# A change to a kernel

A Trainium2 kernel in raw Bass. Each change is traced through the code before it is run; then its result is given, and at the end why.

## The inputs

From the reference program:

~~~python
kernel_name = 'mk_hybrid_d2_jaxref_r8_23c0ad'
~~~

The reference program's inputs, by name, type and shape:

~~~text
L0_attn_a_x: float32 [16, 256, 128]
L0_attn_a_Wq: float32 [128, 1024]
L0_attn_a_Wk: float32 [128, 1024]
L0_attn_a_Wv: float32 [128, 1024]
L0_attn_a_Wo: float32 [1024, 128]
L0_attn_a_bo: float32 [128]
L0_attn_b_W_kqv: float32 [128, 384]
L0_attn_b_m: float32 [16, 1, 1]
L0_ffn_gate_w: float32 [128, 8]
L0_ffn_w1: float32 [8, 128, 512]
L0_ffn_w2: float32 [8, 512, 128]
L1_attn_a_Wqa: float32 [128, 64]
L1_attn_a_Wqb: float32 [64, 128]
L1_attn_a_Wkva: float32 [128, 32]
L1_attn_a_Wkvb: float32 [32, 64]
L1_attn_a_Wout: float32 [128, 128]
L1_attn_a_bout: float32 [128]
L1_attn_b_Wa: float32 [128, 128]
L1_attn_b_Wx: float32 [128, 128]
L1_attn_b_ba: float32 [128]
L1_attn_b_bx: float32 [128]
L1_attn_b_Lam: float32 [128]
L1_ffn_g_info: float32 [12, 2, 128]
L1_ffn_W_qkv: float32 [128, 384]
L1_ffn_W_proj: float32 [128, 128]
L1_ffn_b_proj: float32 [128]
~~~

## The kernel

This version passes the check below. Parts that the changes do not touch are left out, as marked.

~~~python
from contextlib import ExitStack
import concourse.bass as bass
from concourse import mybir
F32 = mybir.dt.float32
BF16 = mybir.dt.bfloat16
I32 = mybir.dt.int32
ALU = mybir.AluOpType
ACT = mybir.ActivationFunctionType
AX = mybir.AxisListType
P = 128
NB = 16
S = 256
NT = S // P
TILES = NB * NT
C = 128
H = 16
EPS = 1e-5
BIG = 1e30
D8 = C // H
# ... lines 20 to 23 left out
        self.sem, self.batch = sem, batch
        self.base, self.k, self.turn = 0, 0, None
    def add(self, n=1):
# ... lines 27 to 32 left out
        self.base, self.k, self.turn = self.base + self.k, 0, turn
    def leave(self, turns):
        assert self.k == 2 * self.batch, (self.sem, self.k, 2 * self.batch)
        self.base, self.k, self.turn = self.base + turns * self.k, 0, None
def wait(eng, sem, value):
    if isinstance(value, int) and value <= 0:
        return
    eng.wait_ge(sem, value)
def batches(eng, tallies, step, units=NB):
    step(-1, 1, True, False, False)
    step(0, 0, True, True, False)
    turns = (units - 2) // 2
# ... lines 45 to 53 left out
class Chain:
    def __init__(self, eng, sem, batch=0, settled=None):
        self.eng, self.t, self.settled = eng, Tally(sem, batch), settled
    def done(self, ins):
        ins.then_inc(self.t.sem, 1)
        self.eng.wait_ge(self.t.sem, self.t.add())
        if self.settled is not None:
            self.eng.sem_inc(self.settled, 1)
# ... lines 62 to 65 left out
def load(nc, K, loads):
    with ExitStack() as ctx:
# ... lines 68 to 70 left out
        own = nc.alloc_semaphore(name="pool_own")
# ... lines 72 to 76 left out
        turned = K.Mb[0][0:16].bitcast(BF16)
# ... lines 78 to 80 left out
        def _(sp):
            for n in range(parts):
                tiles = slice(n * TILES // parts, (n + 1) * TILES // parts)
# ... lines 84 to 140 left out
def norm_stats(K, s, split=False):
    me, ve, mo, vo = (K.moments[:, :, i] for i in (1, 2, 4, 5))
    def on_vector(dve):
        own = s["stat_dve"]
        dve.tensor_tensor(K.mean[:], me, mo, ALU.add).then_inc(own, 1)
        dve.tensor_tensor(K.spread[:], me, mo, ALU.subtract).then_inc(own, 1)
        dve.tensor_tensor(K.var[:], ve, vo, ALU.add).then_inc(own, 1)
        dve.wait_ge(own, 3)
        dve.tensor_scalar(K.mean[:], K.mean[:], 0.5, None, ALU.mult).then_inc(own, 1)
        dve.scalar_tensor_tensor(K.spread[:], K.spread[:], 0.25, K.spread[:], ALU.mult, ALU.mult).then_inc(own, 1)
        dve.tensor_scalar(K.var[:], K.var[:], 1.0 / C, EPS, ALU.mult, ALU.add).then_inc(own, 1)
        dve.wait_ge(own, 6)
        dve.tensor_tensor(K.var[:], K.var[:], K.spread[:], ALU.add).then_inc(s["var_ready"], 1)
        if not split:
            finish(dve)
    def finish(dve):
        own = s["stat_dve"]
        dve.wait_ge(s["rstd_ready"], 1)
        dve.reciprocal(K.rstd[:], K.rstd[:]).then_inc(own, 1)
        dve.wait_ge(own, 7)
        dve.scalar_tensor_tensor(K.shift[:], K.mean[:], -1.0, K.rstd[:], ALU.mult, ALU.mult).then_inc(s["norm_ready"], 1)
    def on_scalar(act):
        act.wait_ge(s["var_ready"], 1)
        act.activation(K.rstd[:], K.var[:], ACT.Sqrt).then_inc(s["rstd_ready"], 1)
    return ((on_vector, finish) if split else on_vector), on_scalar
# ... lines 166 to 170 left out
PAIRS = H // 2
# ... lines 172 to 228 left out
def narrow_attention(nc, K, kind, name, W):
# ... lines 230 to 233 left out
    REG, RH = K.REG, K.REG * H
# ... lines 235 to 239 left out
    with ExitStack() as ctx:
        ctx.enter_context(nc.cleanup_on_exit())
        def sb(n, shape, dt=F32):
            return ctx.enter_context(nc.sbuf_tensor(f"{name}_{n}", shape, dt))
# ... lines 244 to 253 left out
        shifted, spread = [s["shifted0"], s["shifted1"]], [s["spread0"], s["spread1"]]
        w = sb("w", [P, 4 if kind == "rope" else 2, C])
        xn = sb("xn", [P, 2, NT, C])
        xnt = sb("xnt", [P, 2, S])
# ... lines 258 to 278 left out
        if kind == "group":
# ... lines 280 to 282 left out
            negmax, sums, rsum = sb("negmax", [RH, 1]), sb("sums", [RH, 1]), sb("rsum", [RH, 1])
# ... lines 284 to 286 left out
        (stat_dve, finish_dve), stat_act = norm_stats(K, s, split=True)
        block = ctx.enter_context(nc.Block(name))
        fill, count = {}, [0, 0]
# ... lines 290 to 306 left out
        def _(sp):
# ... lines 308 to 323 left out
            for what, i, b in walk("sp"):
                par, turn = b % 2, b // 2
# ... lines 326 to 363 left out
        def _(pe):
# ... lines 365 to 384 left out
            for what, i, b in walk("pe"):
# ... lines 386 to 407 left out
                elif what == "max":
                    if i == 0:
                        if b == 0:
                            pe.wait_ge(s["rows"], ROWS_LANDED)
                            pe.wait_ge(s["weights"], 1)
                            wait(pe, s["set_act"], {"slope": 1, "group": 1, "rope": 2}[kind])
                        pe.wait_ge(landed[b % 2], LANDED * (b // 2 + 1))
                    wait(pe, s["maxed"], PAIRS * b + i)
# ... lines 416 to 431 left out
                elif what == "score":
                    if i == 0:
                        pe.wait_ge(spread[b % 2], 32 * (b // 2 + 1))
                    wait(pe, s["exps"], PAIRS * b + i)
# ... lines 436 to 450 left out
                elif what == "value":
                    if i == 0:
                        pe.wait_ge(drained[fill["v", b][0]], fill["v", b][1])
                    wait(pe, s["taken"], 2 * (b - 1) + i // 2 + 1)
# ... lines 455 to 471 left out
                elif what == "turnmax":
                    pe.wait_ge(s["split"], b + 1)
# ... lines 474 to 506 left out
        def _(act):
            stat_act(act)
            if kind == "slope":
                act.wait_ge(s["set_pe"], 1)
                act.activation(slope_rows[:], Tp[0:96, 0, :].bitcast(BF16)[:, 0:S], ACT.Copy).then_inc(s["set_act"], 1)
            if kind == "group":
                act.wait_ge(s["set_pe"], 1)
                act.activation(mask_rows[:], Tp[:, 0, :].bitcast(BF16)[:, 0:P], ACT.Copy).then_inc(s["set_act"], 1)
            if kind == "rope":
                act.wait_ge(s["set_pe"], 1)
                act.activation(wa[:], Tp[0:96, 0, 0:C], ACT.Copy).then_inc(s["set_act"], 1)
                act.wait_ge(s["set_pe"], 3)
                act.activation(angles[:].rearrange("p v s -> p (v s)"), Sp[:, 1, :], ACT.Copy).then_inc(s["set_act"], 1)
            act.wait_ge(s["norm_ready"], 1)
            for what, i, b in walk("act"):
                if what == "xn":
                    for t in range(NT):
                        tile = b * NT + t
                        ins = act.activation(xn[:, b % 2, t, :], K.X[:, tile, :], ACT.Identity, bias=K.shift[:, tile:tile + 1],
                                             scale=K.rstd[:, tile:tile + 1])
                    ins.then_inc(s["xn"], 1)
                elif what == "norm":
                    m, filling = fill["norm", b]
                    act.wait_ge(full[m], filling)
                    act.activation(xnt[:, b % 2, :], Mb[m][:, 0:S], ACT.Copy).then_inc(drained[m], 1)
                elif what == "qk":
                    m, filling = fill["qk", b]
                    act.wait_ge(full[m], filling)
                    wait(act, s["part"], 3 * (b - 1))
                    act.activation(qk[:, b % 2].rearrange("p a s -> p (a s)"), Mb[m][:], ACT.Copy).then_inc(drained[m], 1)
                elif what == "v":
                    m, filling = fill["v", b]
                    act.wait_ge(full[m], filling)
                    act.activation(va[:, b % KEEP, :, 0:HK, 0:D8],
                                   Mb[m][:, 0:NT * HK * D8].rearrange("p (t h d) -> p t h d", t=NT, d=D8), ACT.Copy).then_inc(drained[m], 1)
                elif what == "score":
                    act.wait_ge(s["scored"], PAIRS * b + i + 1)
                    wait(act, s["valued"], (PAIRS * b + i - AHEAD) // 2 + 1)
                    keys = S + P if causal else 2 * S
                    act.activation(pr[:, i % AHEAD, :, 0:keys], Tp[:, :, 0:keys], ACT.Exp).then_inc(s["exps"], 1)
                elif what == "take":
                    act.wait_ge(s["valued"], QUADS * b + 2 * i + 2)
                    act.activation(ot[:, i, :], Ob[i][:], ACT.Copy).then_inc(s["taken"], 1)
                elif what == "attn":
# ... lines 551 to 556 left out
                    act.activation(att_t[:, b % 2, first:S], Mb[m][:, first:S], ACT.Copy).then_inc(drained[m], 1)
# ... lines 558 to 561 left out
                elif what == "reg_turn":
                    m, filling = fill["reg_turn", b]
                    act.wait_ge(full[m], filling)
                    act.activation(pxt[:], Mb[m][:, 0:NT * RH], ACT.Copy).then_inc(drained[m], 1)
        @block.vector
        def _(dve):
            own = Chain(dve, s["dve_own"])
            stat_dve(dve)
            if kind == "slope":
# ... lines 571 to 574 left out
                ins.then_inc(s["weights"], 1)
            if kind == "group":
                for z, at in enumerate((W["q_at"], W["k_at"])):
                    dve.tensor_copy(w[:, z, :].rearrange("p (d z j) -> p d z j", d=D8, z=2),
                                    W["qk"][:, at:at + C].rearrange("p (j z d) -> p d z j", z=2, d=D8)).then_inc(s["dve_own"], 1)
                    own.t.add()
                own.done(dve.tensor_reduce(own16[:], K.ident[:].rearrange("p (d h) -> p h d", d=D8), AX.X, ALU.add))
                dve.tensor_copy(own_perm[:].rearrange("p (j z q) -> p z j q", z=2, q=REG),
                                own16[:].rearrange("p (z j) -> p z j", z=2).unsqueeze(3).to_broadcast([P, 2, PAIRS, REG])
                                ).then_inc(s["weights"], 1)
            if kind == "rope":
# ... lines 586 to 597 left out
                dve.tensor_copy(wv[:], Sp[:, 0, 32:64]).then_inc(s["weights"], 1)
            finish_dve(dve)
            def moments_of(b):
                for t in range(NT):
                    tile = b * NT + t
                    dve.bn_stats(K.moments[:, tile, :], K.X[:, tile, :]).then_inc(s["stats"], 1)
            for what, i, b in walk("dve"):
# ... lines 605 to 609 left out
                if what == "max":
                    dve.wait_ge(s["maxima"], PAIRS * b + i + 1)
                    if i == 0:
                        wait(dve, s["split"], b - 1)
# ... lines 614 to 619 left out
                elif what == "qk":
                    if b == 0:
                        dve.wait_ge(s["set_act"], 2)
                    wait(dve, s["summed"], b)
                    dve.tensor_tensor(by_cos[:], bank[:].rearrange("p (a s) -> p a s", a=2),
                                      angles[:, 0, :].unsqueeze(1).to_broadcast([P, 2, S]), ALU.mult).then_inc(drained[m], 1)
                elif what == "swapped":
                    dve.tensor_tensor(by_sin[:], bank[:].rearrange("p (a s) -> p a s", a=2),
                                      angles[:, 1, :].unsqueeze(1).to_broadcast([P, 2, S]), ALU.mult).then_inc(drained[m], 1)
                elif what == "turnmax":
                    wait(dve, shifted[b % 2], 16 * (b // 2))
                    dve.tensor_copy(rows[:, b % 2, :], bank[0:48].bitcast(BF16)[:, 0:S]).then_inc(drained[m], 1)
                elif what in ("turn0", "turn1"):
# ... lines 633 to 635 left out
                    dve.tensor_tensor(att[:, b % 2, :, 64 * k:64 * k + 64].rearrange("p t (h d) -> p t h d", d=D8), o[:, :, :, 0:D8],
                                      rc[:, k].unsqueeze(3).to_broadcast([P, NT, H // 2, D8]), ALU.mult).then_inc(drained[m], 1)
# ... lines 638 to 643 left out
                elif what == "attn" and kind == "group":
                    dve.wait_ge(s["reg_own"], 4 * b + 4)
                    dve.scalar_tensor_tensor(att_t[:, b % 2, 0:REG], bank[:, 0:REG], 0.5, reg[:, b % KEEP, :],
                                             ALU.mult, ALU.add).then_inc(s["reg_out"], 1)
                elif what == "project":
                    dve.wait_ge(s["biased"], b + 1)
                    x = K.X[:, NT * b:NT * b + NT, :]
# ... lines 651 to 653 left out
                elif what == "reg_scores":
                    dve.tensor_reduce(negmax[:], bank[0:RH, 0:S], AX.X, ALU.max, negate=True).then_inc(s["reg_own"], 1)
                elif what == "reg_sums":
                    dve.wait_ge(drained[fill["reg_scores", b][0]], fill["reg_scores", b][1])
                    dve.tensor_reduce(sums[:], px[:], AX.X, ALU.add).then_inc(s["reg_own"], 1)
                    dve.wait_ge(s["reg_own"], 4 * b + 2)
                    dve.reciprocal(rsum[:], sums[:]).then_inc(s["reg_own"], 1)
                    dve.wait_ge(s["reg_own"], 4 * b + 3)
                    dve.tensor_scalar(pxn[:], px[:], rsum[:], 0.5, ALU.mult, ALU.mult).then_inc(s["reg_probs"], 1)
                elif what == "reg_value":
                    dve.tensor_tensor(rblk[:], bank[:, 0:RH], K.own_head[:], ALU.mult).then_inc(drained[m], 1)
                    dve.wait_ge(drained[m], filling)
                    dve.tensor_reduce(reg[:, b % KEEP, :], rblk[:].rearrange("p (h q) -> p q h", q=REG), AX.X,
                                      ALU.add).then_inc(s["reg_own"], 1)
            dve.wait_ge(s["stats"], TILES)
        @block.gpsimd
        def _(pool):
            own = Chain(pool, s["pool_own"])
            if kind == "slope":
                m = K.slopes[:].rearrange("p (j z) -> p z j", z=2).unsqueeze(1).to_broadcast([P, NT, 2, PAIRS])
                pos = K.position[:].unsqueeze(2).unsqueeze(2).to_broadcast([P, NT, 2, PAIRS])
                for row in (0, 3):
                    own.done(pool.tensor_copy(slope[:], m))
                    if row == 3:
                        own.done(pool.tensor_tensor(slope[:], slope[:], pos, ALU.mult))
                        own.done(pool.tensor_scalar(slope[:], slope[:], -1.0, None, ALU.mult))
# ... lines 680 to 687 left out
            if kind == "rope":
                for v, table in enumerate((K.cos, K.sin)):
                    for z in range(2):
                        ins = pool.tensor_copy(angle_cols[:, :, v, 4 * z:4 * z + 4, :],
                                               table[:, :, 80 * z + 64:80 * z + 68].unsqueeze(3).to_broadcast([P, NT, 4, H]))
# ... lines 693 to 695 left out
            for what, i, b in walk("pool"):
                if what == "split":
# ... lines 698 to 702 left out
                        pool.wait_ge(drained[fill["turnmax", b - 2][0]], fill["turnmax", b - 2][1])
                    low = mx[:, b % 2, :, 0:NT, :]
                    to = [cols[:, b % 2, :, j].rearrange("p t z j -> p z t j") for j in range(3)]
                    own.done(pool.tensor_copy(to[0], low))
                    own.done(pool.tensor_tensor(mrest[:], low, to[0], ALU.subtract))
                    own.done(pool.tensor_copy(to[1], mrest[:]))
                    pool.tensor_tensor(to[2], mrest[:], to[1], ALU.subtract).then_inc(s["split"], 1)
                elif what == "parts":
                    if kind == "rope":
                        pool.wait_ge(drained[fill["swapped", b][0]], fill["swapped", b][1])
                        pool.wait_ge(drained[fill["qk", b][0]], fill["qk", b][1])
                        pool.tensor_tensor(qk[:, b % 2], by_cos[:], by_sin[:], ALU.add).then_inc(s["summed"], 1)
                        pool.wait_ge(s["summed"], b + 1)
                    else:
                        pool.wait_ge(drained[fill["qk", b][0]], fill["qk", b][1])
                    wait(pool, parted[b % 2], 96 * (b // 2))
                    pool.tensor_copy(parts[:, b % 2, 0], qk[:, b % 2]).then_inc(s["part"], 1)
                    pool.wait_ge(s["part"], 3 * b + 1)
                    own.done(pool.tensor_tensor(rest[:], qk[:, b % 2], parts[:, b % 2, 0], ALU.subtract))
                    pool.tensor_copy(parts[:, b % 2, 1], rest[:]).then_inc(s["part"], 1)
                    pool.wait_ge(s["part"], 3 * b + 2)
                    pool.tensor_tensor(parts[:, b % 2, 2], rest[:], parts[:, b % 2, 1], ALU.subtract).then_inc(s["part"], 1)
                elif what == "reg_v":
                    pool.wait_ge(drained[fill["v", b][0]], fill["v", b][1])
                    pool.tensor_copy(vplain[:].rearrange("p t (h d) -> p t h d", d=D8), va[:, b % KEEP, :, :, 0:D8]).then_inc(s["reg_v"], 1)
                elif what == "reg_q":
                    if b == 0:
                        pool.wait_ge(s["weights"], 1)
                    pool.tensor_tensor(qblk[:, b % 2].rearrange("p (h q) -> p h q", q=REG),
                                       qk[:, b % 2, 0, 0:REG].unsqueeze(1).to_broadcast([P, H, REG]),
                                       own_perm[:].rearrange("p (h q) -> p h q", q=REG), ALU.mult).then_inc(s["reg_q"], 1)
                elif what == "bias":
                    pool.wait_ge(s["xn"], b + 1)
                    x = K.X[:, NT * b:NT * b + NT, :]
                    pool.tensor_tensor(x, x, W["bias"].unsqueeze(1).to_broadcast([P, NT, C]), ALU.add).then_inc(s["biased"], 1)
def groups(nc, K, name, W):
    REG = K.REG
    with ExitStack() as ctx:
        ctx.enter_context(nc.cleanup_on_exit())
# ... lines 742 to 855 stand in the diff
            but_registers(first_q[:], first[:], 1.0)
            but_registers(first_k[:], first[:], 0.0)
# ... lines 858 to 900 stand in the diff
            dve.wait_ge(s["mm"], 1)
            own.done(dve.tensor_reduce(two[:], banks[4][0:2, 0:P], AX.X, ALU.max))
            dve.tensor_scalar(diag[:], K.ident[0:2, 0:2], two[:], None, ALU.mult).then_inc(s["spread"], 1)
            dve.wait_ge(s["all"], 1)
            own.done(dve.tensor_copy(both[:], banks[5][:, 0:2]))
            own.done(dve.tensor_tensor(span[:], both[:, 0:1], both[:, 1:2], ALU.add))
            own.done(dve.reciprocal(span[:], span[:]))
            own.done(dve.tensor_scalar(sim[:], sim[:], both[:, 0:1], span[:], ALU.add, ALU.mult))
            own.done(dve.tensor_scalar(first[:], sim[:], 0.9, None, ALU.is_gt))
            dve.tensor_scalar(second[:], first[:], -1.0, 1.0, ALU.mult, ALU.add).then_inc(s["pos"], 1)
            dve.wait_ge(s["pos"], 3)
            own.done(dve.tensor_scalar(K.mask[:, 0, :], first_q[:], -BIG, None, ALU.mult))
            own.done(dve.tensor_scalar(K.mask[:, 1, :], first_q[:], BIG, -BIG, ALU.mult, ALU.add))
            own.done(dve.tensor_copy(K.mask[:, 2, :], second_k[:]))
            own.done(dve.tensor_copy(K.mask[:, 3, :], first_k[:]))
E8 = 8
CAP = 2 * S // E8
HID = 512
HC = HID // P
def route(nc, K, name, W):
    with ExitStack() as ctx:
        ctx.enter_context(nc.cleanup_on_exit())
        def sb(n, shape, dt=F32):
            return ctx.enter_context(nc.sbuf_tensor(f"{name}_r_{n}", shape, dt))
        s = {n: nc.alloc_semaphore(name=f"{name}_r_{n}") for n in (
            "stat_dve", "var_ready", "rstd_ready", "norm_ready", "xn", "turned", "xnt", "logits", "copied",
            "less_max", "exps", "probs", "by_expert", "own", "slots", "by_token")}
        xn, xnt = sb("xn", [P, 2, NT, C]), sb("xnt", [P, 2, S])
        logit = sb("logit", [P, NT, NB, E8])
        greatest, total, inv = sb("greatest", [P, NT * NB]), sb("total", [P, NT * NB]), sb("inv", [P, NT * NB])
        work = [sb("work0", [P, S]), sb("work1", [P, S])]
        top, taken, place = sb("top", [P, 8]), sb("taken", [P, S]), sb("place", [P, S])
        zeros = sb("zeros", [P, S])
        stat_dve, stat_act = norm_stats(K, s)
        block = ctx.enter_context(nc.Block(name + "_r"))
        banks = K.banks
        turns = NB // 2
        @block.scalar
        def _(act):
            stat_act(act)
            act.wait_ge(s["norm_ready"], 1)
            def normed(n, par):
                for t in range(NT):
                    tile = bass.ds(n * NT + t, 1)
                    ins = act.activation(xn[:, par, t, :], K.X[:, tile, :].rearrange("p a c -> p (a c)"), ACT.Identity,
                                         bias=K.shift[:, tile], scale=K.rstd[:, tile])
                ins.then_inc(s["xn"], 1)
            def batch(n, par, count, more=True):
                act.wait_ge(s["turned"], count)
                act.activation(xnt[:, par, :], banks[par][:, 0:S], ACT.Copy).then_inc(s["xnt"], 1)
                if more:
                    normed(n + 2, par)
            normed(0, 0)
            normed(1, 1)
            with act.Fori(0, turns - 1) as i:
                batch(i * 2, 0, i * 2 + 1)
                batch(i * 2 + 1, 1, i * 2 + 2)
            batch(NB - 2, 0, NB - 1, False)
            batch(NB - 1, 1, NB, False)
# ... lines 960 to 962 left out
        def _(pe):
            def turn(par, count):
                pe.wait_ge(s["xn"], count)
                wait(pe, s["xnt"], count - 2)
                for t in range(NT):
                    ins = pe.transpose(banks[par][:, t * P:(t + 1) * P], xn[:, par, t, :], K.ident[:])
                ins.then_inc(s["turned"], 1)
            def batch(par, count, more=True):
                if more:
                    turn(1 - par, count + 1)
                pe.wait_ge(s["xnt"], count)
                wait(pe, s["copied"], count - 2)
                for t in range(NT):
                    ins = pe.matmul(banks[2 + par][:, t * E8:(t + 1) * E8], xnt[:, par, t * P:(t + 1) * P], W["gate"],
                                    start=True, stop=True)
                ins.then_inc(s["logits"], 1)
            turn(0, 1)
            batch(0, 1)
            batch(1, 2)
            with pe.Fori(1, turns - 1) as i:
                batch(0, i * 2 + 1)
                batch(1, i * 2 + 2)
            batch(0, NB - 1)
            batch(1, NB, False)
            pe.wait_ge(s["probs"], 1)
            for t in range(NT):
                ins = pe.transpose(banks[4][:, t * P:(t + 1) * P], K.prob[:, t].rearrange("p b e -> p (b e)"), K.ident[:])
            ins.then_inc(s["by_expert"], 1)
            pe.wait_ge(s["slots"], 1)
            for t in range(NT):
                ins = pe.transpose(banks[5][:, t * P:(t + 1) * P], place[:, t * P:(t + 1) * P], K.ident[:])
            ins.then_inc(s["by_token"], 1)
        @block.vector
        def _(dve):
            stat_dve(dve)
            def batch(n, par, count):
                dve.wait_ge(s["logits"], count)
                dve.tensor_copy(logit[:, :, bass.ds(n, 1), :], banks[2 + par][:, 0:NT * E8].rearrange(
                    "p (t a e) -> p t a e", a=1, e=E8)).then_inc(s["copied"], 1)
# ... lines 1002 to 1009 left out
            dve.wait_ge(s["copied"], NB)
# ... lines 1011 to 1017 left out
            dve.tensor_tensor(prob, prob, inv[:].unsqueeze(2).to_broadcast([P, NT * NB, E8]), ALU.mult).then_inc(s["probs"], 1)
# ... lines 1019 to 1048 left out
def experts(nc, K, name, W):
    U = 2
    UNITS = NB // U
    with ExitStack() as outer:
        outer.enter_context(nc.cleanup_on_exit())
        K.prob = outer.enter_context(nc.sbuf_tensor(f"{name}_prob", [P, NT, NB, E8], F32))
        K.slot = outer.enter_context(nc.sbuf_tensor(f"{name}_slot", [P, NT, NB, E8], F32))
        route(nc, K, name, W)
        ctx = outer
        def sb(n, shape, dt=F32):
            return ctx.enter_context(nc.sbuf_tensor(f"{name}_{n}", shape, dt))
# ... lines 1060 to 1064 left out
        xn = sb("xn", [P, 2, U, NT, C])
# ... lines 1066 to 1071 left out
        count_i, count = sb("count_i", [P, CAP], I32), sb("count", [P, CAP])
# ... lines 1073 to 1082 left out
        def _(pe):
# ... lines 1084 to 1087 left out
            def step(n, par, do_a, do_b, do_e):
                nxt = 1 - par
                for what, i in expert_schedule(do_a, do_b, do_e):
                    b, filling = bank_of(fill, what, i)
                    if b is not None:
                        bank = Mb[b]
                        wait(pe, drained[b], fill[b].value(1))
# ... lines 1095 to 1109 left out
                    elif what == "up":
# ... lines 1111 to 1113 left out
                        wait(pe, s["gelu"], up_t.add() - 2)
# ... lines 1115 to 1118 left out
                    elif what == "down":
                        if i % 4 == 0:
                            wait(pe, s["kept"], down_t.add() - 2)
# ... lines 1122 to 1137 left out
        def _(act):
# ... lines 1139 to 1141 left out
            def step(n, par, do_a, do_b, do_e):
                nxt = 1 - par
                for what, i in expert_schedule(do_a, do_b, do_e):
# ... lines 1145 to 1151 left out
                    elif what == "gather":
                        act.wait_ge(full[b], filling)
                        act.activation(xi[:, nxt, :, i, :], Mb[b][:].rearrange("p (e l) -> p e l", l=CAP),
                                       ACT.Copy).then_inc(drained[b], 1)
                    elif what == "up":
                        act.wait_ge(s["up"], up_t.add())
                        wait(act, s["down"], down_t.add() - 2)
# ... lines 1159 to 1161 left out
        def _(dve):
# ... lines 1163 to 1165 left out
            def step(n, par, do_a, do_b, do_e):
                nxt = 1 - par
                for what, i in expert_schedule(do_a, do_b, do_e):
# ... lines 1169 to 1184 left out
                    elif what == "add":
# ... lines 1186 to 1191 left out
                        for k in range(U * NT):
                            tile = bass.ds((n - 1) * U * NT + k, 1)
                            dve.bn_stats(K.moments[:, tile, :].rearrange("p a m -> p (a m)"),
                                         K.X[:, tile, :].rearrange("p a c -> p (a c)")).then_inc(s["stats"], 1)
# ... lines 1196 to 1200 left out
        def _(pool):
# ... lines 1202 to 1205 left out
            def step(n, par, do_a, do_b, do_e):
                nxt = 1 - par
                for what, i in expert_schedule(do_a, do_b, do_e):
                    if what == "onehot":
                        for u in range(U):
                            for t in range(NT):
                                pool.wait_ge(s["onehot"], onehot_t.add())
                                prob = K.prob[:, t, bass.ds((n + 1) * U + u, 1), :].rearrange("p a e -> p (a e)")
                                pool.tensor_tensor(gp[:, nxt, t, :, u, :], g[:, nxt, t, :, u, :],
                                                   prob.unsqueeze(2).to_broadcast([P, E8, CAP]), ALU.mult).then_inc(s["weighed"], 1)
            batches(pool, [onehot_t], step, UNITS)
def recurrent(nc, K, name, W):
    with ExitStack() as ctx:
        ctx.enter_context(nc.cleanup_on_exit())
        def sb(n, shape, dt=F32):
            return ctx.enter_context(nc.sbuf_tensor(f"{name}_{n}", shape, dt))
# ... lines 1222 to 1224 left out
        xn, xnt = sb("xn", [P, 2, NT, C]), sb("xnt", [P, 2, S])
        r, i_gate = sb("r", [P, NB, S]), sb("i_gate", [P, 2, S])
        ix, a, root = sb("ix", [P, NB, S]), sb("a", [P, NB, S]), sb("root", [P, NB, S])
# ... lines 1228 to 1230 left out
        stat_dve, stat_act = norm_stats(K, s)
        block = ctx.enter_context(nc.Block(name))
        banks = K.banks
        turns = NB // 2
        @block.scalar
        def _(act):
            act.wait_ge(s["lam"], 1)
            act.activation(soft[:, 0:1], lam[:, 0:1], ACT.Exp, scale=-1.0).then_inc(s["rate_own"], 1)
# ... lines 1239 to 1244 left out
            def normed(n, par):
                for t in range(NT):
                    tile = bass.ds(n * NT + t, 1)
                    ins = act.activation(xn[:, par, t, :], K.X[:, tile, :].rearrange("p a c -> p (a c)"), ACT.Identity,
                                         bias=K.shift[:, tile], scale=K.rstd[:, tile])
                ins.then_inc(s["xn"], 1)
            def batch(n, par, count, more=True):
                act.wait_ge(s["turned"], count)
                wait(act, s["inputs"], count - 2)
                act.activation(xnt[:, par, :], banks[par][:, 0:S], ACT.Copy).then_inc(s["xnt"], 1)
                if more:
                    normed(n + 2, par)
                act.wait_ge(s["gates"], count)
                act.activation(r[:, bass.ds(n, 1), :].rearrange("p a s -> p (a s)"), banks[2 + par][:, 0:S], ACT.Sigmoid, bias=W["ba"])
                act.activation(i_gate[:, par, :], banks[2 + par][:, S:2 * S], ACT.Sigmoid, bias=W["bx"]).then_inc(s["gated"], 1)
# ... lines 1260 to 1276 left out
        def _(pe):
# ... lines 1278 to 1280 left out
            def turn(par, count):
                pe.wait_ge(s["xn"], count)
                wait(pe, s["xnt"], count - 2)
                for t in range(NT):
                    ins = pe.transpose(banks[par][:, t * P:(t + 1) * P], xn[:, par, t, :], K.ident[:])
                ins.then_inc(s["turned"], 1)
            def batch(par, count, more=True):
                if more:
                    turn(1 - par, count + 1)
                pe.wait_ge(s["xnt"], count)
                wait(pe, s["gated"], count - 2)
                for w in range(2):
                    ins = pe.matmul(banks[2 + par][:, w * S:(w + 1) * S], wt[:, w, :], xnt[:, par, :], start=True, stop=True)
                ins.then_inc(s["gates"], 1)
# ... lines 1295 to 1314 left out
            dve.tensor_scalar(lam[:, 1:2], lam[:, 2:3], 0.0, None, ALU.max).then_inc(s["own"], 1)
# ... lines 1316 to 1319 left out
            dve.tensor_tensor(rate[:], lam[:, 1:2], soft[:, 1:2], ALU.add).then_inc(s["own"], 1)
            dve.wait_ge(s["own"], 3)
            dve.tensor_scalar(rate[:], rate[:], -8.0, None, ALU.mult).then_inc(s["rate"], 1)
            def batch(n, par, count):
                dve.wait_ge(s["gated"], count)
                dve.tensor_tensor(ix[:, bass.ds(n, 1), :].rearrange("p a s -> p (a s)"), i_gate[:, par, :], xnt[:, par, :],
                                  ALU.mult).then_inc(s["inputs"], 1)
# ... lines 1327 to 1379 left out
def wide_attention(nc, K, name, W):
    fills = [sum(b == m for banks in WIDE_BANK.values() for b in banks) for m in range(2)]
    with ExitStack() as ctx:
        ctx.enter_context(nc.cleanup_on_exit())
        def sb(n, shape, dt=F32):
            return ctx.enter_context(nc.sbuf_tensor(f"{name}_{n}", shape, dt))
# ... lines 1386 to 1390 left out
        xn, xnt = sb("xn", [P, 2, NT, C]), sb("xnt", [P, 2, S])
# ... lines 1392 to 1403 left out
        stat_dve, stat_act = norm_stats(K, s)
# ... lines 1405 to 1627 left out
def program(nc, A, out):
    K = Kept()
    K.REG = 5
    ctx = ExitStack()
    with ctx:
        def sb(n, shape, dt=F32):
            return ctx.enter_context(nc.sbuf_tensor(n, shape, dt))
        K.X = sb("x", [P, TILES, C])
        K.moments = sb("moments", [P, TILES, 6])
        K.mean, K.spread, K.var = sb("mean", [P, TILES]), sb("spread", [P, TILES]), sb("var", [P, TILES])
        K.rstd, K.shift = sb("rstd", [P, TILES]), sb("shift", [P, TILES])
        K.ident, K.ident16 = sb("ident", [P, P]), sb("ident16", [P, P], BF16)
        K.choose = sb("choose", [P, 192], BF16)
        K.corner_qk, K.corner_kq = sb("corner_qk", [P, 64], BF16), sb("corner_kq", [P, 64], BF16)
        K.position_i, K.position = sb("position_i", [P, NT], I32), sb("position", [P, NT])
        K.own_head = sb("own_head", [P, K.REG * H])
        K.not_first = sb("not_first", [64, K.REG * H], BF16)
        K.mask = sb("mask", [P, 4, TILES], BF16)
        K.va = sb("va", [P, KEEP, NT, H, 32])
        K.Sp, K.Tp = (ctx.enter_context(nc.psum_tensor(n, [P, 2, 512], F32)) for n in ("maxima", "scores"))
        banks = [K.Sp[:, 0, :], K.Sp[:, 1, :], K.Tp[:, 0, :], K.Tp[:, 1, :]]
        banks += [ctx.enter_context(nc.psum_tensor(f"bank{n}", [P, 512], F32)) for n in range(4, 8)]
        K.rows_dram = nc.dram_tensor("rows_dram", [16, S], BF16).ap()
        K.slope_dram = nc.dram_tensor("slope_dram", [6, 2, PAIRS, S], BF16).ap()
        K.mask_dram = nc.dram_tensor("mask_dram", [4, TILES, P], BF16).ap()
        K.shift_dram = nc.dram_tensor("shift_dram", [2, 3, 2, PAIRS, S], BF16).ap()
        K.stack_dram = nc.dram_tensor("stack_dram", [2, 2, PARTS, D8, 2, PAIRS, S], BF16).ap()
        K.Sb, K.Tb, K.Ob, K.Mb = banks[0:2], banks[2:4], banks[4:6], banks[6:8]
        K.banks = banks
        K.x_in = A["L0_attn_a_x"].rearrange("b (t p) c -> p (b t) c", p=P)
# ... lines 1658 to 1664 left out
        K.slopes = row("slopes", A["L0_attn_b_m"].rearrange("h a b -> (h a b)"), H)
# ... lines 1666 to 1673 left out
        K.cos, K.sin = weight("cos", [P, NT, 160], A["cos"]), weight("sin", [P, NT, 160], A["sin"])
# ... lines 1675 to 1680 left out
        K.guide = row("guide", A["L1_ffn_g_info"][0, 0, :], C)
# ... lines 1682 to 1721 left out
def kernel(**inputs):
# ... lines 1723 to 1732 left out
    inv = (1.0 / 10000.0 ** (np.arange(0, D8, 2, dtype=np.float32) / D8)).astype(np.float32)
    angle = np.outer(np.arange(S, dtype=np.float32), inv).astype(np.float32)
    scale = np.repeat(np.float32([D8 ** -0.5, 1.0]), [H, 4])
# ... lines 1736 to 1746 left out
~~~

## The check

Each version is built for the chip and then run in the instruction-level simulator with its race detector on. The run must end, and the outputs must be finite and agree with the reference within bounds. A version can fail by a data race, a semaphore race, a deadlock, NaN or inf, wrong values, a read of memory that it has not written, or a refusal by the build. The simulator fills memory that was never written with NaN and refuses most reads of bytes that still belong to an earlier tile.

## Change 1, to the kernel above

~~~diff
--- before.py
+++ after.py
@@ -742,114 +742,87 @@
         def sb(n, shape, dt=F32):
             return ctx.enter_context(nc.sbuf_tensor(f"{name}_g_{n}", shape, dt))
         s = {n: nc.alloc_semaphore(name=f"{name}_g_{n}") for n in (
-            "stat_dve", "var_ready", "rstd_ready", "norm_ready", "xn", "turned", "xnt", "q_full", "q_read",
-            "squared", "summed", "sums", "blocks", "own", "guided", "inv", "pool_own", "ends", "mm", "two", "spread", "all",
-            "pos", "ready", "scaled")}
+            "stat_dve", "var_ready", "rstd_ready", "norm_ready", "xn", "turned", "xnt", "q_full", "squared", "summed",
+            "dots", "inverted", "g_squared", "g_summed", "g_root", "own", "weights", "root", "sim", "ends", "mm", "spread", "all",
+            "pos", "scaled")}
         xn = sb("xn", [P, 2, NT, C])
         xnt = sb("xnt", [P, 2, S])
-        q = sb("q", [P, 2, S])
         square = sb("square", [P, 2, S])
-        own_block, guide_block, g_column = sb("own_block", [P, H]), sb("guide_block", [P, H]), sb("g_column", [P, 1])
-        g_sq, g_sum, g_inv, g_half = sb("g_sq", [P, C]), sb("g_sum", [P, H]), sb("g_inv", [P, H]), sb("g_half", [P, H])
-        guide = sb("guide", [P, C])
-        dots_squares, inv = sb("dots_squares", [P, TILES, 2, H]), sb("inv", [P, TILES, H])
-        dots, squares = dots_squares[:, :, 0, :], dots_squares[:, :, 1, :]
+        w = sb("w", [P, C + H])
+        g_sq, g_sum, g_norm = sb("g_sq", [P, C]), sb("g_sum", [P, H]), sb("g_norm", [P, H])
+        g_dot = sb("g_dot", [P, H])
+        squares, dots, inv = sb("squares", [P, 2, NT, H]), sb("dots", [P, TILES, H]), sb("inv", [P, TILES, H])
         sim, low, top = sb("sim", [P, TILES]), sb("low", [P, TILES]), sb("top", [P, TILES])
         ends, two, diag, ones = sb("ends", [P, 2]), sb("two", [2, 1]), sb("diag", [2, 2]), sb("ones", [2, P])
         both, span, first = sb("both", [P, 2]), sb("span", [P, 1]), sb("first", [P, TILES])
         first_q, first_k, second_k, second = sb("first_q", [P, TILES]), sb("first_k", [P, TILES]), sb("second_k", [P, TILES]), sb("second", [P, TILES])
-        stat_dve, stat_act = norm_stats(K, s)
+        (stat_dve, stat_finish), stat_act = norm_stats(K, s, split=True)
         block = ctx.enter_context(nc.Block(name + "_g"))
         banks = K.banks
-        turns = NB // 2
+        def queries(n):
+            return banks[2 + n % 2][:, 0:NT * (C + H)].rearrange("p (t c) -> p t c", t=NT)
         @block.scalar
         def _(act):
             stat_act(act)
+            act.wait_ge(s["g_summed"], 1)
+            act.activation(g_norm[:], g_sum[:], ACT.Sqrt).then_inc(s["g_root"], 1)
             act.wait_ge(s["norm_ready"], 1)
-            def normed(n, par):
+            def normed(n):
+                wait(act, s["turned"], n - 1)
                 for t in range(NT):
-                    tile = bass.ds(n * NT + t, 1)
-                    ins = act.activation(xn[:, par, t, :], K.X[:, tile, :].rearrange("p a c -> p (a c)"), ACT.Identity,
+                    tile = slice(n * NT + t, n * NT + t + 1)
+                    ins = act.activation(xn[:, n % 2, t, :], K.X[:, n * NT + t, :], ACT.Identity,
                                          bias=K.shift[:, tile], scale=K.rstd[:, tile])
                 ins.then_inc(s["xn"], 1)
-            def batch(n, par, count, more=True):
-                act.wait_ge(s["turned"], count)
-                act.activation(xnt[:, par, :], banks[par][:, 0:S], ACT.Copy).then_inc(s["xnt"], 1)
-                if more:
-                    normed(n + 2, par)
-                act.wait_ge(s["q_full"], count)
-                wait(act, s["summed"], count - 2)
-                act.activation(q[:, par, :], banks[2 + par][:, 0:S], ACT.Copy).then_inc(s["q_read"], 1)
-            normed(0, 0)
-            normed(1, 1)
-            batch(0, 0, 1)
-            batch(1, 1, 2)
-            with act.Fori(1, turns - 1) as i:
-                batch(i * 2, 0, i * 2 + 1)
-                batch(i * 2 + 1, 1, i * 2 + 2)
-            batch(NB - 2, 0, NB - 1, False)
-            batch(NB - 1, 1, NB, False)
-            act.wait_ge(s["sums"], NB)
-            act.activation(inv[:], squares, ACT.Sqrt).then_inc(s["inv"], 1)
+            for n in range(2):
+                normed(n)
+            for n in range(NB):
+                if n + 2 < NB:
+                    normed(n + 2)
+                wait(act, s["summed"], n - 1)
+                act.wait_ge(s["q_full"], n + 1)
+                act.activation(square[:, n % 2, :].rearrange("p (t c) -> p t c", t=NT), queries(n)[:, :, 0:C],
+                               ACT.Square).then_inc(s["squared"], 1)
+            act.wait_ge(s["inverted"], NB)
+            act.activation(inv[:], inv[:], ACT.Sqrt).then_inc(s["root"], 1)
         @block.tensor
         def _(pe):
-            pe.wait_ge(s["scaled"], 1)
-            def turn(par, count):
-                pe.wait_ge(s["xn"], count)
-                wait(pe, s["xnt"], count - 2)
+            def turn(n):
+                pe.wait_ge(s["xn"], n + 1)
+                wait(pe, s["xnt"], n - 1)
                 for t in range(NT):
-                    ins = pe.transpose(banks[par][:, t * P:(t + 1) * P], xn[:, par, t, :], K.ident[:])
+                    ins = pe.transpose(banks[n % 2][:, t * P:(t + 1) * P], xn[:, n % 2, t, :], K.ident[:])
                 ins.then_inc(s["turned"], 1)
-            def batch(par, count, more=True):
-                if more:
-                    turn(1 - par, count + 1)
-                pe.wait_ge(s["xnt"], count)
-                wait(pe, s["q_read"], count - 2)
-                pe.matmul(banks[2 + par][:, 0:S], W["q"], xnt[:, par, :], start=True, stop=True).then_inc(s["q_full"], 1)
-            def head_sums(par, count):
-                wait(pe, s["sums"], count - 2)
-                pe.wait_ge(s["squared"], count)
+            def query(n):
+                pe.wait_ge(s["xnt"], n + 1)
+                if n == 0:
+                    pe.wait_ge(s["weights"], 2)
+                wait(pe, s["squared"], n - 1)
+                wait(pe, s["dots"], n - 1)
                 for t in range(NT):
-                    tokens = slice(t * P, (t + 1) * P)
-                    pe.matmul(banks[4 + par][:, 2 * t * H:(2 * t + 1) * H], q[:, par, tokens], guide_block[:], start=True, stop=True)
-                    ins = pe.matmul(banks[4 + par][:, (2 * t + 1) * H:(2 * t + 2) * H], square[:, par, tokens], own_block[:],
-                                    start=True, stop=True)
-                ins.then_inc(s["summed"], 1)
-            turn(0, 1)
-            batch(0, 1)
-            batch(1, 2)
-            pe.wait_ge(s["blocks"], 1)
-            head_sums(0, 1)
-            with pe.Fori(1, turns - 1) as i:
-                batch(0, i * 2 + 1)
-                head_sums(1, i * 2)
-                batch(1, i * 2 + 2)
-                head_sums(0, i * 2 + 1)
-            batch(0, NB - 1)
-            head_sums(1, NB - 2)
-            batch(1, NB, False)
-            head_sums(0, NB - 1)
-            head_sums(1, NB)
+                    ins = pe.matmul(queries(n)[:, t, :], xnt[:, n % 2, t * P:(t + 1) * P], w[:], start=True, stop=True)
+                ins.then_inc(s["q_full"], 1)
+            turn(0)
+            for n in range(NB):
+                if n + 1 < NB:
+                    turn(n + 1)
+                query(n)
             pe.wait_ge(s["ends"], 2)
             pe.transpose(banks[4][0:2, 0:P], ends[:], K.ident[:]).then_inc(s["mm"], 1)
             pe.wait_ge(s["spread"], 1)
             pe.matmul(banks[5][:, 0:2], ones[:], diag[:], start=True, stop=True).then_inc(s["all"], 1)
         @block.gpsimd
         def _(pool):
-            own = Chain(pool, s["pool_own"])
-            own.done(pool.memset(g_half[:], -0.5))
-            own.done(pool.memset(ones[:], 1.0))
-            own.done(pool.tensor_tensor(g_sq[:], K.guide[:], K.guide[:], ALU.mult))
-            pool.wait_ge(s["guided"], 1)
-            own.done(pool.tensor_tensor(g_inv[:], g_sum[:], g_half[:], ALU.pow))
-            own.done(pool.tensor_tensor(guide[:].rearrange("p (h d) -> p h d", d=D8),
-                                        K.guide[:].rearrange("p (h d) -> p h d", d=D8),
-                                        g_inv[:].unsqueeze(2).to_broadcast([P, H, D8]), ALU.mult))
+            pool.tensor_tensor(g_sq[:], K.guide[:], K.guide[:], ALU.mult).then_inc(s["g_squared"], 1)
+            pool.memset(ones[:], 1.0)
+            if "scale" in W:
+                pool.wait_ge(s["scaled"], 1)
+            pool.tensor_copy(w[:, 0:C], W["q"]).then_inc(s["weights"], 1)
             def but_registers(dst, src, fill):
                 return pool.affine_select(out=dst.rearrange("p (b t) -> p b t", t=NT), in_=src.rearrange("p (b t) -> p b t", t=NT),
                                           compare_op=ALU.is_ge, fill=fill, base=-REG, pattern=[[0, NB], [P, NT]],
                                           channel_multiplier=1)
-            pool.wait_ge(s["inv"], 2)
+            pool.wait_ge(s["sim"], 1)
             but_registers(low[:], sim[:], BIG)
             but_registers(top[:], sim[:], -BIG).then_inc(s["pos"], 1)
             pool.wait_ge(s["pos"], 2)
@@ -858,43 +831,45 @@
             but_registers(second_k[:], second[:], 0.0).then_inc(s["pos"], 1)
         @block.vector
         def _(dve):
+            own = Chain(dve, s["own"])
             stat_dve(dve)
+            dve.wait_ge(s["g_squared"], 1)
+            dve.tensor_reduce(g_sum[:], g_sq[:].rearrange("p (h d) -> p h d", d=D8), AX.X, ALU.add).then_inc(s["g_summed"], 1)
+            stat_finish(dve)
             if "scale" in W:
-                dve.wait_ge(s["norm_ready"], 1)
                 dve.tensor_scalar(W["scale"][0], W["scale"][0], W["scale"][1], None, ALU.mult).then_inc(s["scaled"], 1)
-            else:
-                dve.memset(sim[:], 0.0).then_inc(s["scaled"], 1)
-            dve.wait_ge(s["pool_own"], 3)
-            dve.tensor_reduce(g_sum[:], g_sq[:].rearrange("p (h d) -> p h d", d=D8), AX.X, ALU.add).then_inc(s["guided"], 1)
-            own = Chain(dve, s["own"])
-            own.done(dve.tensor_copy(own_block[:], K.own_head[:].rearrange("p (h q) -> p h q", q=REG)[:, :, 0]))
-            dve.wait_ge(s["pool_own"], 5)
-            own.done(dve.tensor_tensor(g_sq[:], guide[:], K.ident[:], ALU.mult))
-            own.done(dve.tensor_reduce(g_column[:], g_sq[:], AX.X, ALU.add))
-            dve.tensor_scalar(guide_block[:], own_block[:], g_column[:], None, ALU.mult).then_inc(s["blocks"], 1)
-            def squares_of(par, count):
-                dve.wait_ge(s["q_read"], count)
-                wait(dve, s["summed"], count - 2)
-                dve.tensor_tensor(square[:, par, :], q[:, par, :], q[:, par, :], ALU.mult).then_inc(s["squared"], 1)
-            def keep(n, par, count):
-                dve.wait_ge(s["summed"], count)
-                dve.tensor_copy(dots_squares[:, bass.ds(n * NT, NT)],
-                                banks[4 + par][:, 0:NT * 2 * H].rearrange("p (t z h) -> p t z h", t=NT, z=2)).then_inc(s["sums"], 1)
-            squares_of(0, 1)
-            squares_of(1, 2)
-            keep(0, 0, 1)
-            with dve.Fori(1, turns) as i:
-                squares_of(0, i * 2 + 1)
-                keep(i * 2 - 1, 1, i * 2)
-                squares_of(1, i * 2 + 2)
-                keep(i * 2, 0, i * 2 + 1)
-            keep(NB - 1, 1, NB)
-            dve.wait_ge(s["inv"], 1)
-            dve.wait_ge(s["sums"], NB)
-            own.done(dve.reciprocal(inv[:], inv[:]))
-            own.done(dve.tensor_tensor(dots, dots, inv[:], ALU.mult))
-            own.done(dve.tensor_reduce(sim[:], dots, AX.X, ALU.add))
-            dve.tensor_scalar(sim[:], sim[:], 1.0 / H, None, ALU.mult).then_inc(s["inv"], 1)
+                dve.wait_ge(s["scaled"], 1)
+            dve.wait_ge(s["g_summed"], 1)
+            own.done(dve.tensor_tensor(g_sq[:], W["q"], K.guide[:], ALU.mult))
+            own.done(dve.tensor_reduce(g_dot[:], g_sq[:].rearrange("p (h d) -> p h d", d=D8), AX.X, ALU.add))
+            dve.wait_ge(s["g_root"], 1)
+            own.done(dve.reciprocal(g_norm[:], g_norm[:]))
+            dve.tensor_tensor(w[:, C:C + H], g_dot[:], g_norm[:], ALU.mult).then_inc(s["weights"], 1)
+            def take(n):
+                dve.wait_ge(s["turned"], n + 1)
+                wait(dve, s["q_full"], n - 1)
+                dve.tensor_copy(xnt[:, n % 2, :], banks[n % 2][:, 0:S]).then_inc(s["xnt"], 1)
+            def sums(n):
+                tiles = slice(n * NT, n * NT + NT)
+                dve.wait_ge(s["q_full"], n + 1)
+                dve.tensor_copy(dots[:, tiles, :], queries(n)[:, :, C:C + H]).then_inc(s["dots"], 1)
+                dve.wait_ge(s["squared"], n + 1)
+                wait(dve, s["inverted"], n - 1)
+                dve.tensor_reduce(squares[:, n % 2].rearrange("p t h -> p (t h)"),
+                                  square[:, n % 2, :].rearrange("p (h d) -> p h d", d=D8), AX.X, ALU.add).then_inc(s["summed"], 1)
+                dve.wait_ge(s["summed"], n + 1)
+                dve.reciprocal(inv[:, tiles, :], squares[:, n % 2]).then_inc(s["inverted"], 1)
+            take(0)
+            for n in range(NB):
+                if n + 1 < NB:
+                    take(n + 1)
+                sums(n)
+            dve.wait_ge(s["dots"], NB)
+            dve.wait_ge(s["root"], 1)
+            own.done(dve.tensor_tensor(dots[:], dots[:], inv[:], ALU.mult))
+            own.done(dve.tensor_reduce(sim[:], dots[:], AX.X, ALU.add))
+            dve.tensor_scalar(sim[:], sim[:], 1.0 / H, None, ALU.mult).then_inc(s["sim"], 1)
+            dve.wait_ge(s["sim"], 1)
             dve.wait_ge(s["pos"], 1)
             dve.tensor_reduce(ends[:, 0:1], low[:], AX.X, ALU.min, negate=True).then_inc(s["ends"], 1)
             dve.tensor_reduce(ends[:, 1:2], top[:], AX.X, ALU.max).then_inc(s["ends"], 1)
~~~

### Trace

1. The hunks, in order.
 - Semaphores: `q_read`, `sums`, `blocks`, `guided`, `inv`, `pool_own`, `two` and `ready` go. `dots`, `inverted`, `g_squared`, `g_summed`, `g_root`, `weights`, `root` and `sim` come.
 - Buffers: `q`, `own_block`, `guide_block`, `g_column`, `guide`, `g_inv`, `g_half` and `dots_squares` go. `w` [P,144], `g_norm`, `g_dot`, `squares` [P,2,2,16] and `dots` [P,32,16] come.
 - `norm_stats` is split. `queries(n)` views 288 columns of bank 2+n%2.
 - Scalar: square root of the guide sums, `normed`, Square straight from PSUM, final Sqrt.
 - Tensor: transposes into banks 0/1, and `query` with tokens as output partitions. Banks 4/5 serve only the tail.
 - Pool: `g_sq`, `ones` and the copy of `W["q"]` into `w`.
 - Vector: guide work, `take`, `sums`, the final similarity.

2. Split statistics. `on_vector` raises `stat_dve` to 6 and `var_ready` to 1. Scalar runs `stat_act`, raising `rstd_ready`, and then waits for `g_summed`. Vector produces that after `g_squared`, which Pool raises with its first instruction. `stat_finish` then waits `rstd_ready` 1, raises `stat_dve` to 7, waits 7 and raises `norm_ready`. Scalar needs `norm_ready` only after the `g_root` instruction, which depends on nothing later. There is no cycle.

3. Guide buffers. Pool writes `g_sq` and Vector reads it after `dve.wait_ge(s["g_squared"], 1)`. Could the overwrite of `g_sq` by the `W["q"] * K.guide` product meet the earlier reduction? `dve.wait_ge(s["g_summed"], 1)` stands between. `g_dot` is written and waited by `own.done`. `g_norm` is written by Scalar, waited through `g_root`, inverted in place and waited again. The last product fills `w[:, 128:144]`.

4. Scaling of `W["q"]`. Vector changes `W["scale"][0]` and waits `scaled` 1 before its own read. Pool waits the same value before copying `w[:, 0:C]`. The `else` memset goes along with PE's unconditional `scaled` wait, so no wait is left without an increment. The removed `norm_ready` wait is replaced by position after `stat_finish`; its data (`shift`) are not an operand here. The two halves of `w` each raise `weights`, and PE waits for 2, the whole total.

5. `ones` carries no increment. Who orders it before `pe.matmul(banks[5][:, 0:2], ones[:], diag[:])`? Every Pool core writes its share of `ones` before its share of the `w` copy, whose increment comes when all cores have finished. The Trainium skill's GPSIMD page says the cores are unsynchronised with each other, but each starts its next instruction as soon as it finishes its share of the one before. The completion of the later copy therefore covers the memset, and PE waits `weights` 2 before its first query.

6. Algebra. The old product `W["q"].T @ xnt` gave channels on partitions. The new one, lhsT `xnt[:, tokens]` and rhs `w`, gives [tokens, 144]. Columns 0 to 127 are q. Column 128+h is the sum over input p of xn[p] times the sum over d of Wq[p,8h+d]·guide[8h+d], divided by |guide_h|. That equals q_h·g_h/|g_h|. `K.guide` must be alike on all partitions; the old diagonal pick with `K.ident` and the per-partition `g_sum` relied on the same layout. The square root of the reciprocal of the sum of squares is 1/|q_h|. The sum over h times 1/H is the old value.

7. PSUM shape. t=0 takes columns 0:144 and t=1 takes 144:288, 1152 bytes in all, inside one 2 KiB bank. Each matmul has `start=True`. The second clears the bits of the first but not its data, as the skill's PSUM page says, and nothing accumulates. All readers read fp32. `square` receives [P,2,128]; the reduction sees [P,32,8] and writes [P,32]. The reciprocal sees [P,2,16] on both sides.

8. First trips. Scalar: `normed(0)`, `normed(1)`, then `normed(2)` after `turned` 1. PE: `turn(0)` at `xn` 1, `turn(1)` at `xn` 2, `query(0)` at `xnt` 1 and `weights` 2. Vector: `take(0)` at `turned` 1, `take(1)` at `turned` 2, `sums(0)` at `q_full` 1. Scalar squares at `q_full` 1, Vector reduces at `squared` 1 and inverts at `summed` 1. Everything proceeds.

9. Middle trip n=7. PE `turn(8)` waits `xn` 9 and `xnt` 7, so bank 0 was drained by `take(6)`. `query(7)` waits `xnt` 8, `squared` 6 and `dots` 6, so both readers of batch 5 have left bank 3. Vector's `take(8)` waits `turned` 9 and `q_full` 7, so `query(6)` has left `xnt[0]`. Scalar's `normed(9)` waits `turned` 8, so `turn(7)` has read `xn[1]`. Square 7 waits `summed` 6, so reduction 5 has read `square[1]`. Reduction 7 waits `inverted` 6, so `squares[1]` is free. Vector has done `take(7)` before `sums(6)`, so PE at `query(7)` does not wait on a later Vector step.

10. Last trip n=15. No `normed` or `turn` remains. `take(15)` came before `sums(14)`, PE runs `query(15)`, and both readers finish. `inverted` reaches 16 and Scalar takes the root of the whole `inv`. Vector waits `dots` 16 and `root` 1 before the product. Each semaphore in the loop but `weights`, whose wait takes the whole total, has one producing engine, so no wait can be met by a rival increment.

11. One bank, two readers. Both `act.wait_ge(s["q_full"], n + 1)` and `dve.wait_ge(s["q_full"], n + 1)` release on the same event. Square then reads columns 0:128 and 144:272 of bank 2+n%2, while `tensor_copy(dots...)` reads the 16 columns beside each. Does anything order them? Scalar's other waits reach only `summed` n-1, and Vector waits `squared` n+1 only after the copy. Nothing does. The skill's PSUM page says that on the chip a ScalarE read with a VectorE read of one bank and quadrant raises `PSUM_COLLISION`. As memory accesses they are two reads of disjoint bytes, with no write among them. Whether the simulator's detector counts a read pair as a bank conflict is not shown by any printed line. This stays open.

12. Write against read on a shared bank. PE writing bank 2 or 3 is held by both `squared` and `dots`; PE writing bank 0 or 1 is held by `xnt`. Every pair that includes a write is ordered.

13. Tail. Pool waits `sim` 1 and writes `low` and `top`, raising `pos` to 1. Vector waits `sim` 1 and `pos` 1, raises `ends` to 2, PE transposes to bank 4, and `spread` and `all` follow. Vector raises `pos` to 2 and Pool to 3. Vector rewrites `sim` only after `pos` 1, when Pool has read it. The old `inv` counts 1 and 2 are replaced consistently by `root` 1 and `sim` 1.

14. Space. `q` [P,2,S] and the wide `guide` leave, while `w` adds 576 bytes per partition. The total shrinks.

15. Weighing. Synchronisation, values, shapes and first writes all close. The only open item is the unordered pair of reads in one PSUM bank: a genuine hazard on silicon, met at n=0 if the detector covers reads. A detector of conflicting accesses would normally need a write. The riskiest new access involving a write is `query(n)` refilling a bank with two readers, closed by `wait(pe, s["squared"], n - 1)` and `wait(pe, s["dots"], n - 1)`. The forecast is a pass, with a bank conflict as the alternative.

Verdict before the run: it passes the check (chance of passing: 69 in 100).

### Result

The version failed with a data race.

~~~text
PsumBankConflict: PSUM bank conflict (core 0): Activation READ(scores) and the earlier DVE READ(scores) both use PSUM bank 2, partitions 0-31, and nothing orders them: the earlier instruction is DVE instruction #1799 and engine Activation is only synchronized with DVE instructions through #1797.
Prior Instruction I-17704 : DVE TensorCopy wait:S[l5_group_g_q_full]>=1 out=[dt.float32@l5_group_g_dots_set:[[512, 128], [1, 32]]] in=[dt.float32@scores_set+128:[[1024, 128], [144, 2], [1, 16]]]  update:S[l5_group_g_dots]++1
Current Instruction I-17421 : ACT Activation wait:S[l5_group_g_q_full]>=1 out=[dt.float32@l5_group_g_square_set:[[512, 128], [1, 256]]] in=[dt.float32@scores_set:[[1024, 128], [144, 2], [1, 128]], 0, 1, 0] func=ActivationFunctionType.Square  update:S[l5_group_g_squared]++1
~~~

## Trying a fix

Step 11 found this. DVE #1799 is the `dots` copy and the Activation read is Square, both released by `l5_group_g_q_full` 1 in bank 2. Activation is synchronized only through #1797, so the copy must wait for Square; its `squared` wait stands one line too low.

~~~diff
--- before.py
+++ after.py
@@ -853,6 +853,6 @@
                 tiles = slice(n * NT, n * NT + NT)
                 dve.wait_ge(s["q_full"], n + 1)
+                dve.wait_ge(s["squared"], n + 1)
                 dve.tensor_copy(dots[:, tiles, :], queries(n)[:, :, C:C + H]).then_inc(s["dots"], 1)
-                dve.wait_ge(s["squared"], n + 1)
                 wait(dve, s["inverted"], n - 1)
                 dve.tensor_reduce(squares[:, n % 2].rearrange("p t h -> p (t h)"),
~~~

Square n now completes before copy n reads its bank. Square n+2 is held by `q_full` n+3, behind `query(n + 2)`, which waits `dots` n+1 and so follows copy n. Square n itself needs only `summed` n-1, so no cycle arises. Counts and space stay unchanged. The remaining risk is a fault hidden behind this first conflict, in the tail or in the values; both retrace cleanly, so a pass is likely. Chance of passing: 88 in 100.

The patched version passed the check.

The patched version passed, so with the copy behind Square the check reports no bank conflict, and no second fault shows; it was not run on a chip. The patch cures the fault. Square n waits for more than the `summed` n-1 that the try names: it also waits `q_full` n+1. That needs `query(n)`, which waits on Vector for `take(n)`, for `dots` n-1 and, at n=0, for its increment of `weights`. All come before copy n, so there is still no cycle. The patch gives up the overlap of Square and the `dots` copy within one batch. The other place to mend is Scalar, which could wait for `dots` n+1 before Square; no cycle would arise there either.

## Why change 1 failed

The deciding rule is in the Trainium skill's PSUM page: two engines may not access one bank and quadrant at once, reads against reads and disjoint columns included. Before the change Scalar alone read banks 2 and 3, and Vector took its squares from `q` in SBUF.

A chip would be harmed if the reads overlap: for such a pair the page measured status 1004, and colliding readers mostly got some wrong data. This kernel on a chip was not run.

The trace in hindsight. Step 11 found the exact pair and quoted the right rule, but left it open: "Whether the simulator's detector counts a read pair as a bank conflict is not shown by any printed line." Step 15 then assumed "A detector of conflicting accesses would normally need a write." Nothing supports that. The PSUM page that step 11 cites counts read against read as a collision, so the rule at hand spoke against the assumption.

Step 12 covers only pairs with a write, so it could not close the item of step 11.

Step 5 holds: by the GPSIMD page a core starts its share of the next instruction only when it has finished its share of the one before, and the copy's increment fires only when all cores have finished. The page's warning that consecutive Pool instructions are no barrier concerns one core reading what a different core wrote, which does not happen between the memset and the copy. The counts in steps 8 to 10 hold, and the patched version passed with all of them unchanged.

To carry over. When a change lets two of TensorE, ScalarE and VectorE access the same PSUM bank and quadrant, look for waits that order the two accesses, directly or through another engine, even when both only read and their columns are disjoint.
